# A change to a kernel

A Trainium2 kernel in Tile for eight cores. Each change is traced through the code before it is run; then its result is given, and at the end why.

## The inputs

From the reference program:

~~~python
kernel_name = 'mk_prb_d2_jaxref_r4_18b752'
~~~

The reference program's inputs, by name, type and shape, before any split over the cores:

~~~text
L0_attn_x: bfloat16 [8, 512, 256]
L0_attn_W_DKV: bfloat16 [256, 64]
L0_attn_W_UK: bfloat16 [64, 256]
L0_attn_W_UV: bfloat16 [64, 256]
L0_attn_W_UQ: bfloat16 [256, 256]
L0_attn_W_O: bfloat16 [256, 256]
L0_ffn_w1_w: bfloat16 [1024, 256]
L0_ffn_w1_s: bfloat16 [1024]
L0_ffn_w2_w: bfloat16 [1024, 256]
L0_ffn_w2_s: bfloat16 [1024]
L0_ffn_h1_w: bfloat16 [1024, 1024]
L0_ffn_h1_s: bfloat16 [1024]
L0_ffn_h2_w: bfloat16 [1024, 1024]
L0_ffn_h2_s: bfloat16 [1024]
L0_ffn_w3_w: bfloat16 [256, 1024]
L0_ffn_w3_s: bfloat16 [256]
L1_attn_Wqkv: bfloat16 [768, 256]
L1_attn_Wout: bfloat16 [256, 256]
L1_attn_Wpos: bfloat16 [16, 4]
L1_attn_coeffs: bfloat16 [4, 101]
L1_ffn_controller: bfloat16 [256, 16, 4]
L1_ffn_f1: bfloat16 [256, 16, 4, 64]
L1_ffn_f2: bfloat16 [16, 4, 64, 256]
L1_ffn_bias: bfloat16 [16, 4, 64]
~~~

## The kernel

This version passes the check below. Parts that the changes do not touch are left out, as marked.

~~~python
import numpy as np
import ml_dtypes
import concourse.bass as bass
import concourse.tile as tile
from concourse import mybir
from concourse.replica_groups import get_cc_xor_peer_info
BF = mybir.dt.bfloat16
F32 = mybir.dt.float32
I32 = mybir.dt.int32
A = mybir.ActivationFunctionType
OP = mybir.AluOpType
AX = mybir.AxisListType
_SHIFT = 20.0
_SUM_MIN = 1e-25
_SUM_MAX = 1e30
_BIAS_MAX = 4.0
_BATCH = ("core_a", "core_b", "hbm")
def input_shard_spec():
    return {"L0_attn_x": (_BATCH, None, None)}
def _const_bf16():
    c = np.zeros((128, 128 + 128 + 1024 + 32), np.float32)
    p = np.arange(128)
    c[:, 0:128] = np.eye(128)
    c[:, 128:256] = (np.arange(128)[None, :] >= p[:, None])
    u = np.abs(np.arange(1024) - 511).astype(np.float32)
    idx = np.round((u / np.float32(511)) * np.float32(127))
    idx = np.clip(idx, 0, 127)
    c[:, 256:288] = (p[:, None] // 16 == np.arange(32)[None, :])
    c[:, 288:1312] = np.maximum(idx[None, :] - p[:, None], 0) * (p[:, None] < 101)
    return c.astype(ml_dtypes.bfloat16)
def _const_f32():
    p = np.arange(128)
    c = np.zeros((128, 24), np.float32)
    c[:, 0] = (p // 16) % 2 == 0
    c[:, 1] = (p // 16) % 2 == 1
    c[:, 2:18] = np.linspace(0.0, 1e-6, 16, dtype=np.float32)[None, :]
    for m in range(4):
        c[:, 18 + m] = (p // 16) % 4 == m
    c[:, 22] = p % 2 == 0
    c[:, 23] = 4.0 * (p % 2 == 1)
    return c
def kernel(tc: tile.TileContext, ins: dict, outs: list) -> None:
# ... lines 43 to 46 left out
    b_scr = nc.dram_tensor("b_scr", [16, 1024], F32)
    e_scr = nc.dram_tensor("e_scr", [16, 1024], BF)
    i_scr = nc.dram_tensor("i_scr", [32, 64, 256], BF)
# ... lines 50 to 56 left out
    ):
        with tc.block(schedule_with_timeline_sim=True):
            def load2(name, d, cols, eng=nc.sync):
                t = wp.tile([128, 2, cols], BF, name=name)
                eng.dma_start(t[:], d.rearrange("(a p) c -> p a c", p=128))
                return t
            def loadT(name, d, rows_, cols):
                t = wp.tile([128, cols // 128, rows_], BF, name=name)
                nc.sync.dma_start_transpose(t[:], d)
                return t
            warm = rp.tile([128, 512], BF, name="warm", tag="P", bufs=6)
            nc.vector.memset(warm[:], 0.0)
            wps = pmm.tile([128, 512], F32, name="mm", tag="mm")
            for _ in range(19):
                nc.tensor.matmul(wps[:], warm[:, 0:128], warm[:], start=True, stop=True)
            x_sb = ap.tile([128, 4, 256], BF, name="x_sb")
            nc.sync.dma_start(x_sb[:], ins["L0_attn_x"][:, :, :].rearrange("o (t p) d -> p (o t) d", p=128))
            ca = wp.tile([128, 288], BF, name="ca")
            nc.scalar.dma_start(ca[:], cb_d[:, 0:288])
            ident, causal, blk = ca[:, 0:128], ca[:, 128:256], ca[:, 256:288]
            cf = wp.tile([128, 24], F32, name="cf")
# ... lines 78 to 81 left out
            wuk = wp.tile([64, 256], BF, name="wuk")
            nc.scalar.dma_start(wuk[:], ins["L0_attn_W_UK"][:, :])
            wuv = wp.tile([64, 256], BF, name="wuv")
# ... lines 85 to 87 left out
            rows = wp.tile([64, 128], BF, name="rows")
# ... lines 89 to 93 left out
            coef = wp.tile([4, 101], BF, name="coef")
            nc.gpsimd.dma_start(coef[:], ins["L1_attn_coeffs"][:, :])
            wposT = wp.tile([4, 16], BF, name="wposT")
            nc.gpsimd.dma_start(wposT[:], ins["L1_attn_Wpos"][:, :].rearrange("h f -> f h"), allow_slow_non_contiguous=True)
            w3s = wp.tile([128, 256], BF, name="w3s")
            nc.gpsimd.dma_start(w3s[:], ins["L0_ffn_w3_s"][:].partition_broadcast(128))
            h1T = loadT("h1T", ins["L0_ffn_h1_w"][:, :], 1024, 1024)
            cm = wp.tile([128, 1024], BF, name="cm")
# ... lines 102 to 108 left out
            def mmt(shape, dt=F32):
                return pmm.tile(shape, dt, name="mm", tag="mm")
            nh = ap.tile([128, 4], F32, name="nh")
            nc.gpsimd.memset(nh[:], -0.5)
            def transpose4(src, dst, flipped=None):
                for c in range(2):
                    ps = mmt([128, 512], BF)
                    for t in range(4):
                        nc.tensor.transpose(ps[:, 128 * t : 128 * t + 128], src[:, t, 128 * c : 128 * c + 128], ident)
                    nc.vector.tensor_copy(dst[:, c, :], ps[:])
                    if flipped is not None:
                        nc.vector.tensor_copy(
                            flipped[:, c, :].rearrange("p (t k) -> p t k", t=4),
                            ps[:].rearrange("p (t k) -> p t k", t=4)[:, :, ::-1],
                        )
            rec = ap.tile([128, 128], F32, name="rec")
            cnt = ap.tile([128, 2], BF, name="cnt")
            def count_safe(layer):
                r = rec[:, 64 * layer : 64 * layer + 64]
                ok = rp.tile([128, 64], F32, name="ok", tag="ok", bufs=2)
                nc.vector.tensor_scalar(ok[:], r, 1.0 / _SUM_MAX, None, OP.is_ge)
                nc.vector.scalar_tensor_tensor(
                    ok[:], r, 1.0 / _SUM_MIN, ok[:], OP.is_le, OP.mult, accum_out=cnt[:, layer : layer + 1]
                )
            def unsafe_flag():
                ps = mmt([1, 1])
                nc.tensor.matmul(ps[:], cnt[:, 0:1], ones[:], start=True, stop=False)
                nc.tensor.matmul(ps[:], b_ok[:], ones[0:16, :], start=False, stop=False)
                nc.tensor.matmul(ps[:], cnt[:, 1:2], ones[:], start=False, stop=True)
                flag = ap.tile([1, 1], I32, name="flag")
                nc.vector.tensor_scalar(flag[:], ps[:], 2 * 8192 + 16 - 0.5, None, OP.is_lt)
                return flag
            def safe_attention(qT, keys, v_sb, ctx, causal_layer):
                band = wp.tile([128, 896], F32, name="band", tag="w1T")
                if causal_layer:
                    nc.gpsimd.memset(band[:, 0:384], 0.0)
                    nc.gpsimd.memset(band[:, 384:896], -1e30)
                    nc.vector.tensor_tensor(band[:, 384:512], causal, ident, OP.subtract)
                    nc.vector.tensor_scalar(band[:, 384:512], band[:, 384:512], -1e30, None, OP.mult)
                with tc.For_i(0, 4, 1) as qt:
                    qx = rp.tile([128, 2, 128], BF, name="qx", tag="t2", bufs=2)
                    nc.vector.tensor_copy(qx[:], qT[:, :, bass.ds(qt * 128, 128)])
                    for h in range(16):
                        c = h // 8
                        rows_, kx = keys(h)
                        if not causal_layer:
                            band = wp.tile([128, 896], F32, name="band", tag="w1T")
                            nc.sync.dma_start(band[:], bass.AP(b_scr, 1024 * h, [[1, 128], [1, 896]]))
                        sps = psc.tile([128, 2, 512], F32, name="sps", tag="sps")
                        nc.tensor.matmul(sps[:, 0, :], qx[rows_, c, :], kx, start=True, stop=True)
                        lgt = rp.tile([128, 512], F32, name="lgt", tag="th", bufs=2)
                        if causal_layer:
                            nc.vector.scalar_tensor_tensor(
                                lgt[:], sps[:, 0, :], 0.25, band[:, bass.ds(384 - qt * 128, 512)], OP.mult, OP.add
                            )
                        else:
                            for kt in range(4):
                                k_ = slice(128 * kt, 128 * kt + 128)
                                nc.vector.scalar_tensor_tensor(
                                    lgt[:, k_], sps[:, 0, k_], 0.25, band[:, bass.ds(384 - 128 * kt + qt * 128, 128)], OP.mult, OP.add
                                )
                        st = rp.tile([128, 4], F32, name="sst", tag="sst")
                        nc.vector.tensor_reduce(st[:, 0:1], lgt[:], AX.X, OP.max)
                        nc.vector.tensor_scalar(st[:, 1:2], st[:, 0:1], -1.0, None, OP.mult)
                        P = rp.tile([128, 512], BF, name="P", tag="P", bufs=6)
                        nc.scalar.activation(P[:], lgt[:], A.Exp, bias=st[:, 1:2], accum_out=st[:, 2:3])
                        nc.vector.reciprocal(st[:, 3:4], st[:, 2:3])
                        tps = mmt([128, 512], BF)
                        for kt in range(4):
                            nc.tensor.transpose(tps[:, 128 * kt : 128 * kt + 128], P[:, 128 * kt : 128 * kt + 128], ident)
                        PT = rp.tile([128, 512], BF, name="PT", tag="P", bufs=6)
                        nc.vector.tensor_copy(PT[:], tps[:])
                        ops = mmt([128, 16])
                        for kt in range(4):
                            nc.tensor.matmul(
                                ops[:], PT[:, 128 * kt : 128 * kt + 128], v_sb[:, kt, h, 0:16], start=kt == 0, stop=kt == 3
                            )
                        nc.vector.tensor_scalar(
                            ctx[:, bass.ds(qt, 1), 16 * h : 16 * h + 16].rearrange("p a d -> p (a d)"), ops[:], st[:, 3:4], None, OP.mult
                        )
            eps = wp.tile([128, 1], F32, name="eps")
            nc.gpsimd.memset(eps[:], 1e-5)
            shift = wp.tile([128, 1], F32, name="shift")
            nc.gpsimd.memset(shift[:], -_SHIFT)
            ones = wp.tile([128, 1], BF, name="ones")
            nc.gpsimd.memset(ones[:], 1.0)
            blkf = ap.tile([128, 8], F32, name="blkf")
            nc.vector.tensor_copy(blkf[:], blk[:, 0:8])
            sc = wp.tile([128, 64], F32, name="sc")
# ... lines 198 to 200 left out
            w1h = wp.tile([128, 8], F32, name="w1h")
            nc.vector.tensor_scalar(w1h[:], sc[:, 0:8], 0.5, None, OP.mult)
            s12 = wp.tile([128, 8], F32, name="s12")
            nc.vector.tensor_tensor(s12[:], w1h[:], sc[:, 8:16], OP.mult)
            h1s, h2s, ebias = sc[:, 16:24], sc[:, 24:32], sc[:, 32:64]
            xn0 = ap.tile([128, 4, 256], BF, name="xn0")
            xn0T = ap.tile([128, 2, 512], BF, name="xn0T")
            st0 = ap.tile([128, 4, 6], F32, name="st0")
            mv0 = ap.tile([128, 4, 2], F32, name="mv0")
            rs0 = ap.tile([128, 4], F32, name="rs0")
# ... lines 211 to 225 left out
            qT = ap.tile([128, 2, 512], BF, name="qT", bufs=2)
            kE = ap.tile([128, 2, 512], BF, name="kE")
            kO = ap.tile([128, 2, 512], BF, name="kO")
            v_sb = ap.tile([128, 4, 16, 17], BF, name="v_sb", bufs=2)
            nc.gpsimd.memset(v_sb[:, :, :, 16:17], 1.0)
            ckvT = ap.tile([64, 512], BF, name="ckvT")
# ... lines 232 to 235 left out
            def qk0(c):
                ps = mmt([128, 512])
                for a in range(2):
                    nc.tensor.matmul(ps[:], wuq[:, a, 128 * c : 128 * c + 128], xn0T[:, a, :], start=a == 0, stop=a == 1)
                nc.scalar.copy(qT[:, c, :], ps[:])
                ps = mmt([128, 512])
                nc.tensor.matmul(ps[:], wuk[:, 128 * c : 128 * c + 128], ckvT[:], start=True, stop=True)
                nc.scalar.activation(kE[:, c, :], ps[:], A.Copy, scale=maskE)
                nc.vector.tensor_scalar(kO[:, c, :], ps[:], maskO, None, OP.mult)
# ... lines 245 to 251 left out
            ctx = ap.tile([128, 4, 256], BF, name="ctx", bufs=2)
            def score(dst, qT, kx, rows_, c, kt, q0, W):
                nc.tensor.matmul(
                    dst, kx[rows_, c, 128 * kt : 128 * kt + 128], qT[rows_, c, q0 : q0 + W], start=True, stop=True
                )
            def keys0(h):
                r = 32 * (h % 8 // 2)
                return slice(r, r + 32), (kO if h % 2 else kE)[r : r + 32, h // 8, :]
            def pv(cps, P, v_sb, kt, q0, heads, g, qts, first, last):
                for n, i in enumerate(heads):
                    for qt in qts:
                        nc.tensor.matmul(
                            cps[:, qt, i, :],
                            P(n)[:, 128 * qt - q0 : 128 * qt - q0 + 128],
                            v_sb[:, kt, 4 * g + i, :],
                            start=first and n == 0 and qt == qts[0],
                            stop=last and n == len(heads) - 1 and qt == qts[-1],
                            skip_group_check=True,
                        )
            def scores4(qT, kE, kO, g, kt, q0, W):
                sps = psc.tile([128, 2, 2, 256], F32, name="sps", tag="sps")
                for par, kx in enumerate((kE, kO)):
                    for j in range(2):
                        r = 64 * (g % 2) + 32 * j
                        score(sps[:, j, par, 0:W], qT, kx, slice(r, r + 32), g // 2, kt, q0, W)
                P = rp.tile([128, 2, 2, 256], BF, name="P", tag="P", bufs=6)
                e = nc.scalar.activation(P[:, :, :, 0:W], sps[:, :, :, 0:W], A.Exp, bias=shift[:], scale=0.25)
                return P, e
            def scores2(qT, kx, g, kt, q0, W):
                sps = psc.tile([128, 2, 512], F32, name="sps", tag="sps")
                for j in range(2):
                    r = 64 * (g % 2) + 32 * j
                    score(sps[:, j, 0:W], qT, kx, slice(r, r + 32), g // 2, kt, q0, W)
                P = rp.tile([128, 2, 512], BF, name="P", tag="P", bufs=6)
                e = nc.scalar.activation(P[:, :, 0:W], sps[:, :, 0:W], A.Exp, bias=shift[:], scale=0.25)
                return P, e
            def behind(ins, other):
                tc.add_manual_dep(
                    ins.ins,
                    other.ins.name,
                    mybir.DependencyInfo(mybir.DependencyClass.NoSync, mybir.DependencyReason.DATA),
                    reason="order on the engine",
                )
            def finish_group(cps, g, rec, ctx):
                rg = rec[:, 16 * g : 16 * g + 16].rearrange("p (t r) -> p t r", t=4)
                nc.vector.reciprocal(rg, cps[:, :, :, 16])
                nc.vector.tensor_tensor(
                    ctx[:, :, 64 * g : 64 * g + 64].rearrange("p t (r d) -> p t r d", r=4),
                    cps[:, :, :, 0:16],
                    rg.unsqueeze(3).to_broadcast([128, 4, 4, 16]),
                    OP.mult,
                )
            state = {}
            def l0_front(g, kt):
                W = 512 - 128 * kt
                q0 = 128 * kt
                out_ = []
                if W <= 256:
                    P, e = scores4(qT, kE, kO, g, kt, q0, W)
                    diag = P[:, :, :, 0:128].rearrange("p j k q -> p (j k) q")
                    nc.vector.tensor_tensor(diag, diag, causal.unsqueeze(1).to_broadcast([128, 4, 128]), OP.mult)
                    out_.append((lambda n: P[:, n // 2, n % 2, :], range(4)))
                else:
                    for par, kx in enumerate((kE, kO)):
                        P, e = scores2(qT, kx, g, kt, q0, W)
                        diag = P[:, :, 0:128]
                        nc.vector.tensor_tensor(diag, diag, causal.unsqueeze(1).to_broadcast([128, 2, 128]), OP.mult)
                        out_.append((lambda n, P=P: P[:, n, :], (par, 2 + par)))
                state["exp"] = e
                return out_
            def l0_back(g, kt, parts):
                if kt == 0:
                    state["cps"] = pctx.tile([128, 4, 4, 17], F32, name="cps", tag="cps")
                for n, (P, heads) in enumerate(parts):
                    pv(state["cps"], P, v_sb, kt, 128 * kt, heads, g, range(kt, 4), kt == 0 and n == 0, kt == 3)
                if kt == 3:
                    finish_group(state["cps"], g, rec[:, 0:64], ctx)
            hT = ap.tile([128, 8, 512], BF, name="hT")
            u1 = ap.tile([128, 8, 512], BF, name="u1")
            g1 = u1
            g2 = ap.tile([128, 8, 512], BF, name="g2", tag="hT")
            def ffn_in(m):
                if m % 2:
                    pair = psc.tile([128, 2, 512], F32, name="sps", tag="sps")
                    pa, pb = pair[:, 0, :], pair[:, 1, :]
                else:
                    pa, pb = mmt([128, 512])[:], mmt([128, 512])[:]
                for w, p_ in ((w1T, pa), (w2T, pb)):
                    for a in range(2):
                        nc.tensor.matmul(p_, w[:, a, 128 * m : 128 * m + 128], xn0T[:, a, :], start=a == 0, stop=a == 1)
                th = rp.tile([128, 512], F32, name="th", tag="th", bufs=2)
                nc.scalar.activation(th[:], pa, A.Tanh, scale=w1h[:, m : m + 1])
                t2 = rp.tile([128, 512], F32, name="t2", tag="t2", bufs=2)
                nc.vector.scalar_tensor_tensor(t2[:], th[:], 1.0, pa, OP.add, OP.mult)
                nc.vector.scalar_tensor_tensor(hT[:, m, :], pb, s12[:, m : m + 1], t2[:], OP.mult, OP.mult)
            def ffn_h1(m):
                ps = mmt([128, 512])
                for a in range(8):
                    nc.tensor.matmul(ps[:], h1T[:, a, 128 * m : 128 * m + 128], hT[:, a, :], start=a == 0, stop=a == 7)
                nc.vector.tensor_scalar(u1[:, m, :], ps[:], h1s[:, m : m + 1], None, OP.mult)
            b_ok = wp.tile([16, 1], BF, name="b_ok")
            E = wp.tile([128, 16, 896], BF, name="E")
            At = wp.tile([101, 16], BF, name="At")
            e_sb = ap.tile([16, 1024], BF, name="e_sb", tag="xn1F")
            def bias_rows(i):
                psb = mmt([16, 512])
                nc.tensor.matmul(psb[:], At[:], cm[0:101, 512 * i : 512 * i + 512], start=True, stop=True)
                return psb
            def position_bias():
                psA = mmt([101, 16])
                nc.tensor.matmul(psA[:], coef[:], wposT[:], start=True, stop=True)
                nc.vector.tensor_scalar(At[:], psA[:], 1.0 / 127.0, None, OP.mult)
                lim = wp.tile([16, 2], F32, name="lim")
                for i in range(2):
                    ps = bias_rows(i)
                    e_ = e_sb[:, 512 * i : 512 * i + 512]
                    nc.vector.tensor_reduce(lim[:, i : i + 1], ps[:], AX.X, OP.max, apply_absolute_value=True)
                    tb = rp.tile([16, 512], BF, name="tb", tag="tb", bufs=1)
                    nc.scalar.activation(e_, ps[:], A.Exp)
                    nc.vector.tensor_scalar(tb[:], ps[:], cf[0:16, 23:24], None, OP.mult)
                    nc.vector.scalar_tensor_tensor(e_, e_, cf[0:16, 22:23], tb[:], OP.mult, OP.add)
                nc.vector.tensor_scalar(lim[:, 1:2], lim[:, 1:2], _BIAS_MAX, None, OP.is_le)
                nc.vector.scalar_tensor_tensor(b_ok[:], lim[:, 0:1], _BIAS_MAX, lim[:, 1:2], OP.is_le, OP.mult)
                nc.sync.dma_start(e_scr[:, :], e_sb[:])
                nc.sync.dma_start(E[:], bass.AP(e_scr, 0, [[1, 128], [1024, 16], [1, 896]]))
            def store_bias():
                b_sb = ap.tile([16, 1024], F32, name="b_sb", tag="x1")
                for i in range(2):
                    nc.vector.tensor_copy(b_sb[:, 512 * i : 512 * i + 512], bias_rows(i)[:])
                nc.sync.dma_start(b_scr[:, :], b_sb[:])
            def load_f1():
                return load2("f1", ins["L1_ffn_f1"][:, :, :, :].rearrange("d e s f -> d (e s f)"), 4096)
            f1_fast = load_f1()
            f2 = wp.tile([128, 32, 256], BF, name="f2")
# ... lines 386 to 388 left out
            wqk = wp.tile([128, 2, 512], BF, name="wqk")
# ... lines 390 to 397 left out
            quads = [(g, kt) for g in range(4) for kt in range(4)]
            parts = {}
            for m in range(8):
                ffn_in(m)
                if m == 1:
                    parts[0] = l0_front(*quads[0])
                if m == 3:
                    qk0(1)
                if m == 5:
                    parts[1] = l0_front(*quads[1])
                    l0_back(*quads[0], parts[0])
            for i in range(2, 17):
                if i < 16:
                    parts[i] = l0_front(*quads[i])
                l0_back(*quads[i - 1], parts[i - 1])
                if i >= 4 and i % 2 == 0:
                    ffn_h1(i // 2 - 2)
                if i == 4:
# ... lines 416 to 421 left out
            def turn_ctx(ctx):
                ctxT = ap.tile([128, 2, 512], BF, name="ctxT")
                transpose4(ctx, ctxT)
                return ctxT
            def ffn_h2(hf, ms):
                cols = slice(256 * hf, 256 * hf + 256)
                for m in ms:
                    ps = mmt([128, 256])
                    for a in range(8):
                        nc.tensor.matmul(ps[:], h2T[:, a, 128 * m : 128 * m + 128], g1[:, a, cols], start=a == 0, stop=a == 7)
                    state["gelu"] = nc.scalar.activation(g2[:, m, cols], ps[:], A.Gelu, scale=h2s[:, m : m + 1])
            class Layer1:
                def __init__(self, ctxT, f1):
                    self.ctxT, self.f1 = ctxT, f1
                    self.x1 = ap.tile([128, 4, 256], F32, name="x1")
                    self.xn1 = ap.tile([128, 4, 256], BF, name="xn1")
                    self.xn1T = ap.tile([128, 2, 512], BF, name="xn1T", tag="xn0T")
                    self.xn1F = ap.tile([128, 2, 512], BF, name="xn1F", tag="xn1F")
                    self.st = ap.tile([128, 4, 6], F32, name="st1")
                    self.mv = ap.tile([128, 4, 2], F32, name="mv1")
                    self.rs = ap.tile([128, 4], F32, name="rs1")
                    self.qT = ap.tile([128, 2, 512], BF, name="qT", bufs=2)
                    self.kM = ap.tile([128, 4, 2, 512], BF, name="kM")
                    self.v = ap.tile([128, 4, 16, 17], BF, name="v_sb", bufs=2)
                    nc.gpsimd.memset(self.v[:, :, :, 16:17], 1.0)
                    self.ctx = ap.tile([128, 4, 256], BF, name="ctx", bufs=2)
                    self.lg = ap.tile([64, 32, 16], F32, name="lg")
                    self.mx = ap.tile([64, 32], F32, name="mx")
                    self.perm = ap.tile([64, 512], BF, name="perm")
                    self.permT = ap.tile([128, 4, 64], BF, name="permT")
                    self.R = wp.tile([128, 4, 8, 64], BF, name="R", tag="w1T")
                    self.S = wp.tile([128, 4, 4, 128], BF, name="S", tag="w2T")
                    self.selT = None
                def norm(self, hf):
                    x1, xn1, st, mv, rs = self.x1, self.xn1, self.st, self.mv, self.rs
                    pr = mmt([128, 2, 256])
                    for i in range(2):
                        t = 2 * hf + i
                        ts_ = slice(128 * t, 128 * t + 128)
                        ps = pr[:, i, :]
                        for c in range(2):
                            nc.tensor.matmul(
                                ps, self.ctxT[:, c, ts_], wo[:, c, :], start=c == 0 and i == 0, stop=False, skip_group_check=True
                            )
                        for a in range(8):
                            nc.tensor.matmul(
                                ps, g2[:, a, ts_], w3x[:, a, :], start=False, stop=a == 7 and i == 1, skip_group_check=True
                            )
                        nc.vector.tensor_tensor(x1[:, t, :], ps, x_sb[:, t, :], OP.add)
                        nc.vector.bn_stats(st[:, t, :], x1[:, t, :])
                        nc.vector.bn_aggr(mv[:, t, :], st[:, t, :])
                        nc.vector.tensor_scalar(rs[:, t : t + 1], mv[:, t, 1:2], 1e-5, None, OP.add)
                        nc.gpsimd.tensor_tensor(rs[:, t : t + 1], rs[:, t : t + 1], nh[:, 0:1], OP.pow)
                        nc.vector.tensor_scalar(
                            xn1[:, t, :], x1[:, t, :], mv[:, t, 0:1], rs[:, t : t + 1], OP.subtract, OP.mult
                        )
                def turn(self, hf):
                    for i in range(2):
                        t = 2 * hf + i
                        ts_ = slice(128 * t, 128 * t + 128)
                        tp = mmt([128, 2, 128], BF)
                        for c in range(2):
                            nc.tensor.transpose(tp[:, c, :], self.xn1[:, t, 128 * c : 128 * c + 128], ident)
                        nc.scalar.copy(self.xn1T[:, :, ts_], tp[:])
                        nc.vector.tensor_copy(self.xn1F[:, :, ts_], tp[:, :, ::-1])
                def keys(self, h):
                    r = 64 * (h % 4 // 2)
                    return slice(r, r + 64), self.kM[r : r + 64, 2 * (h % 8 // 4) + h % 2, h // 8, :]
                def qkv(self, hf):
                    cols = slice(256 * hf, 256 * hf + 256)
                    for c in range(2):
                        ps = mmt([128, 2, 256])
                        for which in (1, 0):
                            o = 256 * which + 128 * c
                            for a in range(2):
                                nc.tensor.matmul(
                                    ps[:, which, :],
                                    wqk[:, a, o : o + 128],
                                    self.xn1T[:, a, cols],
                                    start=a == 0,
                                    stop=a == 1,
                                )
                        kT = rp.tile([128, 256], BF, name="kT", tag="kT", bufs=2)
                        nc.vector.tensor_copy(
                            kT[:].rearrange("p (t k) -> p t k", t=2), ps[:, 1, :].rearrange("p (t k) -> p t k", t=2)[:, :, ::-1]
                        )
                        for m in range(4):
                            nc.vector.tensor_scalar(self.kM[:, m, c, cols], kT[:], cf[:, 18 + m : 19 + m], None, OP.mult)
                        nc.scalar.copy(self.qT[:, c, cols], ps[:, 0, :])
                    ps = mmt([128, 2, 256])
                    for i in range(2):
                        t = 2 * hf + i
                        for a in range(2):
                            nc.tensor.matmul(
                                ps[:, i, :], self.xn1F[:, a, 128 * t : 128 * t + 128], wqkvT[:, a, 512:768], start=a == 0, stop=a == 1
                            )
                    nc.vector.tensor_copy(
                        self.v[:, 2 * hf : 2 * hf + 2, :, 0:16], ps[:].rearrange("p t (h d) -> p t h d", h=16)
                    )
                def choose(self, hf):
                    gs = slice(16 * hf, 16 * hf + 16)
                    lg, mx, perm, permT, R, S = self.lg, self.mx, self.perm, self.permT, self.R, self.S
                    ps = mmt([64, 256])
                    for a in range(2):
                        nc.tensor.matmul(
                            ps[:], ctrl[:, a, :], self.xn1T[:, a, 256 * hf : 256 * hf + 256], start=a == 0, stop=a == 1
                        )
                    nc.vector.tensor_tensor(
                        lg[:, gs, :],
                        ps[:].rearrange("e (g t) -> e g t", t=16),
                        cf[0:64, 2:18].unsqueeze(1).to_broadcast([64, 16, 16]),
                        OP.add,
                    )
                    nc.vector.tensor_reduce(mx[:, gs], lg[:, gs, :], AX.X, OP.max)
                    nc.vector.tensor_tensor(
                        perm[:, 256 * hf : 256 * hf + 256].rearrange("e (g t) -> e g t", t=16),
                        lg[:, gs, :],
                        mx[:, gs].unsqueeze(2).to_broadcast([64, 16, 16]),
                        OP.is_equal,
                    )
                    t2_ = slice(2 * hf, 2 * hf + 2)
                    psP = mmt([128, 2, 64], BF)
                    for i in range(2):
                        t = 2 * hf + i
                        nc.tensor.transpose(psP[:, i, :], perm[:, 128 * t : 128 * t + 128], ident[0:64, 0:64])
                    nc.vector.tensor_copy(permT[:, t2_, :], psP[:])
                    for g in range(8):
                        op = nc.gpsimd.tensor_scalar(
                            R[:, t2_, g, :], permT[:, t2_, :], blkf[:, g : g + 1], 0.0, OP.mult, OP.add
                        )
                    return op
                def gather(self, hf):
                    if self.selT is None:
                        self.selT = ap.tile([128, 2, 64, 32], BF, name="selT", tag="u1")
                    for t in (2 * hf, 2 * hf + 1):
                        for c in range(2):
                            ps = mmt([128, 8, 64])
                            nc.tensor.matmul(
                                ps[:], self.xn1[:, t, 128 * c : 128 * c + 128], self.R[:, t, :, :], start=True, stop=True
                            )
                            nc.vector.tensor_copy(
                                self.selT[:, c, :, 8 * t : 8 * t + 8], ps[:].rearrange("p g e -> p e g")
                            )
                    for t in (2 * hf, 2 * hf + 1):
                        ps = mmt([128, 4, 128], BF)
                        for q in range(4):
                            nc.tensor.transpose(
                                ps[:, q, :], self.R[:, t, 2 * q : 2 * q + 2, :].rearrange("p g e -> p (g e)"), ident
                            )
                        nc.vector.tensor_copy(self.S[:, t, :, :], ps[:])
                def experts_in(self, b):
                    if b == 0:
                        self.innerT = ap.tile([128, 32, 32], BF, name="innerT")
                    if b >= 0:
                        ps = mmt([128, 16, 32])
                        for pr in range(16):
                            for half in range(2):
                                es = 2 * (16 * b + pr) + half
                                for a in range(2):
                                    nc.tensor.matmul(
                                        ps[64 * half : 64 * half + 64, pr, :],
                                        self.f1[:, a, 64 * es : 64 * es + 64],
                                        self.selT[:, a, es, :],
                                        start=a == 0,
                                        stop=a == 1,
                                    )
                        tmp = rp.tile([128, 16, 32], BF, name="itmp", tag="itmp", bufs=2)
                        nc.vector.tensor_tensor(
                            tmp[:], ps[:], ebias[:, 16 * b : 16 * b + 16].unsqueeze(2).to_broadcast([128, 16, 32]), OP.add
                        )
                        nc.vector.tensor_scalar(self.innerT[:, 16 * b : 16 * b + 16, :], tmp[:], 0.0, None, OP.max)
                def experts_out(self, cp):
                    if cp == 0:
                        self.inter = ap.tile([128, 8, 2, 256], BF, name="inter", tag="u1")
                    inter = self.inter
                    if cp >= 0:
                        pst = [mmt([128, 2, 256]) for _ in range(2)]
                        for c2 in range(2):
                            for j in range(4):
                                for half in range(2):
                                    pr = 4 * (2 * cp + c2) + j
                                    nc.tensor.matmul(
                                        pst[half][32 * j : 32 * j + 32, c2, :],
                                        self.innerT[64 * half : 64 * half + 64, pr, :],
                                        f2[64 * half : 64 * half + 64, pr, :],
                                        start=True,
                                        stop=True,
                                        skip_group_check=True,
                                    )
                        for half in range(2):
                            nc.vector.tensor_copy(inter[:, 2 * cp : 2 * cp + 2, half, :], pst[half][:])
                    if cp % 2 == 0:
                        return
                    if cp == 1:
                        self.inter2 = wp.tile([128, 16, 256], BF, name="inter2", tag="f1")
                    hf = cp // 2
                    iv = i_scr[:, :, :].rearrange("g (c j h) d -> j g c h d", c=8, j=4)
                    for j in range(4):
                        nc.sync.dma_start(iv[j, :, 4 * hf : 4 * hf + 4], inter[32 * j : 32 * j + 32, 4 * hf : 4 * hf + 4, :, :])
                    for gp in range(2):
                        p0 = 64 * gp + 32 * hf
                        nc.sync.dma_start(
                            self.inter2[p0 : p0 + 32, :, :],
                            i_scr[:, :, :].rearrange("(n a) e d -> a e n d", a=2)[gp, 32 * hf : 32 * hf + 32],
                        )
                def scatter(self, h):
                    if h == 0:
                        self.ctxT = ap.tile([128, 2, 512], BF, name="ctxT")
                        self.fin = [mmt([128, 2, 256]) for _ in range(2)]
                    for t in (2 * h, 2 * h + 1):
                        for q in range(4):
                            nc.tensor.matmul(
                                self.fin[t // 2][:, t % 2, :],
                                self.S[:, t, q, :],
                                self.inter2[:, 4 * t + q, :],
                                start=t % 2 == 0 and q == 0,
                                stop=False,
                                skip_group_check=True,
                            )
                def out_project(self, c):
                    ps = mmt([128, 512], BF)
                    for t in range(4):
                        nc.tensor.transpose(ps[:, 128 * t : 128 * t + 128], self.ctx[:, t, 128 * c : 128 * c + 128], ident)
                    nc.vector.tensor_copy(self.ctxT[:, c, :], ps[:])
                    for t in range(4):
                        nc.tensor.matmul(
                            self.fin[t // 2][:, t % 2, :],
                            self.ctxT[:, c, 128 * t : 128 * t + 128],
                            woutT[:, c, :],
                            start=False,
                            stop=c == 1 and t % 2 == 1,
                            skip_group_check=True,
                        )
                def result(self):
                    for t in range(2):
                        nc.vector.tensor_tensor(
                            res[:, 2 * t : 2 * t + 2, :], self.fin[t][:], self.x1[:, 2 * t : 2 * t + 2, :], OP.add
                        )
                def scored(self, dst, g, kt, q0, W, pars, after=None):
                    sps = psc.tile([128, 2, len(pars), W], F32, name="sps", tag="sps")
                    off = 384 - 128 * kt + q0
                    for n, par in enumerate(pars):
                        for j in range(2):
                            rows_, kx = self.keys(4 * g + 2 * j + par)
                            nc.tensor.matmul(
                                sps[:, j, n, :],
                                kx[:, 128 * kt : 128 * kt + 128],
                                self.qT[rows_, g // 2, q0 : q0 + W],
                                start=n == 0,
                                stop=par == 0,
                                skip_group_check=True,
                            )
                    if 1 in pars:
                        for j in range(2):
                            nc.tensor.matmul(
                                sps[:, j, 0, :],
                                ident,
                                E[:, 4 * g + 2 * j + 1, off : off + W],
                                start=False,
                                stop=True,
                                skip_group_check=True,
                            )
                    e = nc.scalar.activation(dst, sps[:, :, ::-1, :], A.Exp, bias=shift[:], scale=0.25)
                    if after is not None:
                        behind(e, after)
                    if 0 in pars:
                        d0 = dst[:, :, 0, :]
                        nc.vector.tensor_tensor(d0, d0, E[:, 4 * g : 4 * g + 3 : 2, off : off + W], OP.mult)
                def early(self, g, kt, after):
                    self.scored(
                        paa[:, g, kt, :, :].rearrange("p (j a) q -> p j a q", j=2), g, kt, 0, 256, (1, 0), after
                    )
                def front(self, g, kt):
                    if kt < 2:
                        P = rp.tile([128, 2, 2, 256], BF, name="P", tag="P", bufs=6)
                        self.scored(P[:], g, kt, 256, 256, (1, 0))
                        return [(lambda n: P[:, n // 2, n % 2, :], range(4))]
                    out_ = []
                    for par in (0, 1):
                        P = rp.tile([128, 2, 1, 512], BF, name="P", tag="P", bufs=6)
                        self.scored(P[:], g, kt, 0, 512, (par,))
                        out_.append((lambda n, P=P: P[:, n, 0, :], (par, 2 + par)))
                    return out_
                def back(self, g, kt, parts):
                    if kt == 0:
                        self.cps = pctx.tile([128, 4, 4, 17], F32, name="cps", tag="cps")
                        for k in range(2):
                            pv(self.cps, lambda n: paa[:, g, k, n, :], self.v, k, 0, range(4), g, range(2), k == 0, False)
                    for P, heads in parts:
                        if kt < 2:
                            pv(self.cps, P, self.v, kt, 256, heads, g, range(2, 4), False, False)
                        else:
                            pv(self.cps, P, self.v, kt, 0, heads, g, range(4), False, kt == 3)
                    if kt == 3:
                        finish_group(self.cps, g, rec[:, 64:128], self.ctx)
            res = ap.tile([128, 4, 256], BF, name="res", tag="xn0")
            paa = wp.tile([128, 4, 2, 4, 256], BF, name="paa", tag="h1T")
            l1 = Layer1(turn_ctx(ctx), f1_fast)
            ffn_h2(0, range(8))
            l1.norm(0)
# ... lines 722 to 734 left out
            l1.qkv(1)
            l1.early(2, 0, last_gelu)
            l1.early(2, 1, last_gelu)
            pool_op = l1.choose(1)
            l1.early(3, 0, last_gelu)
            l1.early(3, 1, last_gelu)
            units = [(g, kt) for g in range(4) for kt in range(4)]
            between = {
                0: [lambda: l1.gather(0)],
                1: [lambda: l1.gather(1)],
                2: [lambda: l1.experts_in(0)],
                3: [lambda: l1.experts_in(1)],
                4: [lambda: l1.experts_out(0)],
                5: [lambda: l1.experts_out(1)],
                6: [lambda: l1.experts_out(2)],
                7: [lambda: l1.experts_out(3)],
                14: [lambda: l1.scatter(0), lambda: l1.scatter(1)],
                15: [lambda: l1.out_project(0)],
            }
            for i in range(17):
                if i < 16:
                    parts[i] = l1.front(*units[i])
                if i:
                    l1.back(*units[i - 1], parts[i - 1])
                for step in between.get(i, ()):
                    step()
            l1.out_project(1)
            l1.result()
            count_safe(1)
            flag = unsafe_flag()
            every = wp.tile([128, 4, 8, 256], BF, name="every", tag="h2T")
            for t in range(4):
# ... lines 767 to 769 left out
        with tc.If(unsafe > 0, preferred_fallthrough_block=False):
            ctx_s = ap.tile([128, 4, 256], BF, name="ctx", bufs=2)
            safe_attention(qT, keys0, v_sb, ctx_s, True)
            store_bias()
            again = Layer1(turn_ctx(ctx_s), load_f1())
            for hf in range(2):
                again.norm(hf)
                again.turn(hf)
                again.qkv(hf)
                again.choose(hf)
                again.gather(hf)
            safe_attention(again.qT, again.keys, again.v, again.ctx, False)
            for b in range(2):
                again.experts_in(b)
            for cp in range(4):
                again.experts_out(cp)
            for h in range(2):
                again.scatter(h)
            for c in range(2):
                again.out_project(c)
            again.result()
        lands = [every[:, t, :, :] for t in range(4)]
        with tc.collective(replica_groups=[list(range(8))], shared_outs=[every[:]], sems=4) as cc:
            for arm in tc.SwitchCoreId([mybir.EngineType.Pool]):
                rank = arm.logical % 8
                base = arm.logical - rank
                if rank:
                    to = get_cc_xor_peer_info(arm.logical, rank, node_id_4=arm.node_id_4)
                    for t in range(4):
# ... lines 799 to 805 left out
                        )
                else:
                    cc.wait_entry_barrier(synchronizes=[every[:]])
                    total = sum(
# ... lines 810 to 818 left out
~~~

## The check

Each version is built for the chip and then run in the instruction-level simulator with its race detector on. The run must end, and the outputs must be finite and agree with the reference within bounds. A version can fail by a data race, a semaphore race, a deadlock, NaN or inf, wrong values, a read of memory that it has not written, or a refusal by the build. The simulator fills memory that was never written with NaN and refuses most reads of bytes that still belong to an earlier tile. Tile gives a tile its slot at its first write; tiles of one tag take their slots in the order in which the code first writes them, while other ready work may be reordered; a deadlock over slots is found when the kernel is built.

## Change 1, to the kernel above

~~~diff
--- before.py
+++ after.py
@@ -550,41 +550,37 @@
                             R[:, t2_, g, :], permT[:, t2_, :], blkf[:, g : g + 1], 0.0, OP.mult, OP.add
                         )
                     return op
-                def gather(self, hf):
+                def gather(self, t, c):
                     if self.selT is None:
                         self.selT = ap.tile([128, 2, 64, 32], BF, name="selT", tag="u1")
-                    for t in (2 * hf, 2 * hf + 1):
-                        for c in range(2):
-                            ps = mmt([128, 8, 64])
-                            nc.tensor.matmul(
-                                ps[:], self.xn1[:, t, 128 * c : 128 * c + 128], self.R[:, t, :, :], start=True, stop=True
-                            )
-                            nc.vector.tensor_copy(
-                                self.selT[:, c, :, 8 * t : 8 * t + 8], ps[:].rearrange("p g e -> p e g")
-                            )
-                    for t in (2 * hf, 2 * hf + 1):
-                        ps = mmt([128, 4, 128], BF)
-                        for q in range(4):
-                            nc.tensor.transpose(
-                                ps[:, q, :], self.R[:, t, 2 * q : 2 * q + 2, :].rearrange("p g e -> p (g e)"), ident
-                            )
-                        nc.vector.tensor_copy(self.S[:, t, :, :], ps[:])
-                def experts_in(self, b):
-                    if b == 0:
+                    ps = mmt([128, 8, 64])
+                    nc.tensor.matmul(ps[:], self.xn1[:, t, 128 * c : 128 * c + 128], self.R[:, t, :, :], start=True, stop=True)
+                    nc.vector.tensor_copy(self.selT[:, c, :, 8 * t : 8 * t + 8], ps[:].rearrange("p g e -> p e g"))
+                def spread(self, t):
+                    ps = mmt([128, 4, 128], BF)
+                    for q in range(4):
+                        nc.tensor.transpose(
+                            ps[:, q, :], self.R[:, t, 2 * q : 2 * q + 2, :].rearrange("p g e -> p (g e)"), ident
+                        )
+                    nc.vector.tensor_copy(self.S[:, t, :, :], ps[:])
+                def experts_in(self, b, q):
+                    if b == 0 and q == 0:
                         self.innerT = ap.tile([128, 32, 32], BF, name="innerT")
-                    if b >= 0:
-                        ps = mmt([128, 16, 32])
-                        for pr in range(16):
-                            for half in range(2):
-                                es = 2 * (16 * b + pr) + half
-                                for a in range(2):
-                                    nc.tensor.matmul(
-                                        ps[64 * half : 64 * half + 64, pr, :],
-                                        self.f1[:, a, 64 * es : 64 * es + 64],
-                                        self.selT[:, a, es, :],
-                                        start=a == 0,
-                                        stop=a == 1,
-                                    )
+                    if q == 0:
+                        self.pin = mmt([128, 16, 32])
+                    ps = self.pin
+                    for pr in range(4 * q, 4 * q + 4):
+                        for half in range(2):
+                            es = 2 * (16 * b + pr) + half
+                            for a in range(2):
+                                nc.tensor.matmul(
+                                    ps[64 * half : 64 * half + 64, pr, :],
+                                    self.f1[:, a, 64 * es : 64 * es + 64],
+                                    self.selT[:, a, es, :],
+                                    start=a == 0,
+                                    stop=a == 1,
+                                )
+                    if q == 3:
                         tmp = rp.tile([128, 16, 32], BF, name="itmp", tag="itmp", bufs=2)
                         nc.vector.tensor_tensor(
                             tmp[:], ps[:], ebias[:, 16 * b : 16 * b + 16].unsqueeze(2).to_broadcast([128, 16, 32]), OP.add
@@ -624,20 +620,31 @@
                             self.inter2[p0 : p0 + 32, :, :],
                             i_scr[:, :, :].rearrange("(n a) e d -> a e n d", a=2)[gp, 32 * hf : 32 * hf + 32],
                         )
-                def scatter(self, h):
-                    if h == 0:
+                def moe_steps(self):
+                    for hf in range(2):
+                        for t in (2 * hf, 2 * hf + 1):
+                            for c in range(2):
+                                yield lambda t=t, c=c: self.gather(t, c)
+                    for b in range(2):
+                        for q in range(4):
+                            yield lambda b=b, q=q: self.experts_in(b, q)
+                    for cp in range(4):
+                        yield lambda cp=cp: self.experts_out(cp)
+                    for t in range(4):
+                        yield lambda t=t: self.spread(t)
+                def scatter(self, t):
+                    if t == 0:
                         self.ctxT = ap.tile([128, 2, 512], BF, name="ctxT")
                         self.fin = [mmt([128, 2, 256]) for _ in range(2)]
-                    for t in (2 * h, 2 * h + 1):
-                        for q in range(4):
-                            nc.tensor.matmul(
-                                self.fin[t // 2][:, t % 2, :],
-                                self.S[:, t, q, :],
-                                self.inter2[:, 4 * t + q, :],
-                                start=t % 2 == 0 and q == 0,
-                                stop=False,
-                                skip_group_check=True,
-                            )
+                    for q in range(4):
+                        nc.tensor.matmul(
+                            self.fin[t // 2][:, t % 2, :],
+                            self.S[:, t, q, :],
+                            self.inter2[:, 4 * t + q, :],
+                            start=t % 2 == 0 and q == 0,
+                            stop=False,
+                            skip_group_check=True,
+                        )
                 def out_project(self, c):
                     ps = mmt([128, 512], BF)
                     for t in range(4):
@@ -691,28 +698,24 @@
                     self.scored(
                         paa[:, g, kt, :, :].rearrange("p (j a) q -> p j a q", j=2), g, kt, 0, 256, (1, 0), after
                     )
-                def front(self, g, kt):
+                def front(self, g, kt, par):
                     if kt < 2:
                         P = rp.tile([128, 2, 2, 256], BF, name="P", tag="P", bufs=6)
                         self.scored(P[:], g, kt, 256, 256, (1, 0))
-                        return [(lambda n: P[:, n // 2, n % 2, :], range(4))]
-                    out_ = []
-                    for par in (0, 1):
-                        P = rp.tile([128, 2, 1, 512], BF, name="P", tag="P", bufs=6)
-                        self.scored(P[:], g, kt, 0, 512, (par,))
-                        out_.append((lambda n, P=P: P[:, n, 0, :], (par, 2 + par)))
-                    return out_
-                def back(self, g, kt, parts):
+                        return lambda n: P[:, n // 2, n % 2, :]
+                    P = rp.tile([128, 2, 1, 512], BF, name="P", tag="P", bufs=6)
+                    self.scored(P[:], g, kt, 0, 512, (par,))
+                    return lambda n: P[:, n, 0, :]
+                def back(self, g, kt, par, P):
                     if kt == 0:
                         self.cps = pctx.tile([128, 4, 4, 17], F32, name="cps", tag="cps")
                         for k in range(2):
                             pv(self.cps, lambda n: paa[:, g, k, n, :], self.v, k, 0, range(4), g, range(2), k == 0, False)
-                    for P, heads in parts:
-                        if kt < 2:
-                            pv(self.cps, P, self.v, kt, 256, heads, g, range(2, 4), False, False)
-                        else:
-                            pv(self.cps, P, self.v, kt, 0, heads, g, range(4), False, kt == 3)
-                    if kt == 3:
+                    if kt < 2:
+                        pv(self.cps, P, self.v, kt, 256, range(4), g, range(2, 4), False, False)
+                    else:
+                        pv(self.cps, P, self.v, kt, 0, (par, 2 + par), g, range(4), False, kt == 3 and par == 1)
+                    if kt == 3 and par == 1:
                         finish_group(self.cps, g, rec[:, 64:128], self.ctx)
             res = ap.tile([128, 4, 256], BF, name="res", tag="xn0")
             paa = wp.tile([128, 4, 2, 4, 256], BF, name="paa", tag="h1T")
@@ -738,26 +741,20 @@
             pool_op = l1.choose(1)
             l1.early(3, 0, last_gelu)
             l1.early(3, 1, last_gelu)
-            units = [(g, kt) for g in range(4) for kt in range(4)]
-            between = {
-                0: [lambda: l1.gather(0)],
-                1: [lambda: l1.gather(1)],
-                2: [lambda: l1.experts_in(0)],
-                3: [lambda: l1.experts_in(1)],
-                4: [lambda: l1.experts_out(0)],
-                5: [lambda: l1.experts_out(1)],
-                6: [lambda: l1.experts_out(2)],
-                7: [lambda: l1.experts_out(3)],
-                14: [lambda: l1.scatter(0), lambda: l1.scatter(1)],
-                15: [lambda: l1.out_project(0)],
-            }
-            for i in range(17):
-                if i < 16:
-                    parts[i] = l1.front(*units[i])
+            units = [(g, kt, par) for g in range(4) for kt in range(4) for par in (1, 0)[: 1 + kt // 2][::-1]]
+            steps = l1.moe_steps()
+            for i, u in enumerate(units):
+                parts[u] = l1.front(*u)
                 if i:
-                    l1.back(*units[i - 1], parts[i - 1])
-                for step in between.get(i, ()):
-                    step()
+                    l1.back(*units[i - 1], parts[units[i - 1]])
+                for _ in range(2 if i < 10 else 1):
+                    step = next(steps, None)
+                    if step:
+                        step()
+            for t in range(4):
+                l1.scatter(t)
+            l1.out_project(0)
+            l1.back(*units[-1], parts[units[-1]])
             l1.out_project(1)
             l1.result()
             count_safe(1)
@@ -777,14 +774,11 @@
                 again.turn(hf)
                 again.qkv(hf)
                 again.choose(hf)
-                again.gather(hf)
+            for step in again.moe_steps():
+                step()
             safe_attention(again.qT, again.keys, again.v, again.ctx, False)
-            for b in range(2):
-                again.experts_in(b)
-            for cp in range(4):
-                again.experts_out(cp)
-            for h in range(2):
-                again.scatter(h)
+            for t in range(4):
+                again.scatter(t)
             for c in range(2):
                 again.out_project(c)
             again.result()
~~~

### Trace

1. Hunks in order.
 - `gather(t, c)` now makes one selT block (tag "u1") per call. The S transposes move to `spread(t)` (mm tag, S on tag "w2T", reads R on "w1T").
 - `experts_in(b, q)` does four of 16 pairs per call, into `self.pin`, an mm tile kept over four calls. The bias and max run at `q == 3`.
 - `moe_steps` is a generator of lambdas.
 - `scatter(t)` works per t; `fin` and `ctxT` are made at t == 0.
 - `front` and `back` take `par`, with one P tile per call.
 - The main loop is rebuilt over (g, kt, par) units. Scatter and out_project(0) come after the loop and before the last `back`.
 - The fallback runs all MoE steps before the second `safe_attention`.

2. Units. `(1, 0)[: 1 + kt // 2][::-1]` gives (1,) for kt 0 and 1, and (0, 1) for kt 2 and 3. That is 6 units per g, 24 in all. Unit 0 is (0,0,1), unit 5 is (0,3,1), unit 6 is (1,0,1) and unit 23 is (3,3,1). For kt < 2, `par` is ignored: `scored` gets (1, 0) and `pv` gets `range(4)`, so all four heads are covered once. For kt ≥ 2, heads are (0,2) then (1,3), as before.

3. Is each `back` run exactly once? At trip i the loop runs `l1.back(*units[i - 1], ...)`, so trips 1 to 23 cover units 0 to 22, and `l1.back(*units[-1], ...)` covers 23. Each reads `parts[u]` stored by an earlier `front`. Integer keys left from layer 0 cannot match a tuple. The returned lambda closes over that call's own P, so a later front cannot rebind it.

4. Context accumulation. cps is 4·4·17·4 = 1088 bytes, inside one 2 KiB bank. `start` is true only for k == 0, n == 0, qt == 0 of the paa pass, in the unit with kt 0. The Trainium skill's PSUM page says such a start clears the bits of the whole bank in the written quadrants. All later matmuls lack it, so a column's first write overwrites and its later ones add. Does splitting kt 2 and 3 insert another start? Both calls pass `first=False`, so none. `stop` now comes only for par 1; that page says `last_mm` has no observable effect. `finish_group` runs at kt 3, par 1, when kt 3, par 0 has been issued one unit earlier and is a dependency through cps. The next cps is made at unit 6's back, trip 7, after unit 5's back at trip 6.

5. Steps. Gather gives 2·2·2 = 8, experts_in 8, experts_out 4, spread 4: 24 in total. Trips 0 to 9 take two each, 20 steps; trips 10 to 13 take the four spreads; from 14, `next(steps, None)` yields None and `if step` skips. So gathers fill trips 0–3, experts_in 4–7, experts_out 8–9, spread 10–13. Nothing is left undone before `scatter(0)`. Do the lambdas see late-bound loop variables? `t=t, c=c`, `b=b, q=q`, `cp=cp` and `t=t` bind them.

6. selT. Experts read `self.selT[:, a, es, :]`, all 32 columns (8 per t) for both a. Gather writes `selT[:, c, :, 8 * t : 8 * t + 8]` for t 0..3 and c 0..1, all before the first experts_in step. Coverage is complete. R for t 2,3 comes from `choose(1)`, before the loop.

7. The held `pin`. [128,16,32] fp32 is 2048 bytes, one bank. Call q writes pairs 4q..4q+3; four calls write 0..15 on both 64-partition halves. Each column group is `start` at a == 0, then a == 1 immediately in code; the start of a later group clears bits but leaves finished data, as the PSUM page states. Score and PV matmuls between calls go to psc and pctx tiles, other banks. The read `tmp[:], ps[:]` at q == 3 follows all writes through the tile dependency. For b = 1, q = 0 makes a new pin, so `es` from 32 upward does not land in the first one.

8. Could holding pin starve the mm tag? In trips 4 to 7 the only mm requests are the two pins. The first is released after its q == 3 add, which waits for matmuls earlier in code. experts_out then wants two tiles at once, as before. The pool's buffer count is in left-out lines, yet the peak demand does not grow: pin is one tile, and fin plus an out_project tile is the same three.

9. `innerT` is made at b == 0, q == 0 and first written at q == 3; halves 0:16 and 16:32 are both written before experts_out(0) reads pairs 0..7. The retained `tensor_scalar` to innerT sits in the q == 3 body.

10. Tag chains. "u1": layer's u1, selT, inter; inter's first write in experts_out(0) follows all selT readers in code. "f1": f1's readers are all in experts_in, and inter2's first write is at cp 1. "w2T": S is written only at trips 10–13; its first read is in scatter, after the loop. No older tile's reader follows a newer tile's write.

11. Scatter. fin[0] gets t 0 and 1, fin[1] gets t 2 and 3; `start` only at even t, q 0, so odd t overwrites cleared columns of the same 2 KiB bank. out_project(0) adds after both. It reads ctx columns 0:128, groups 0 and 1, finished at back of units 5 and 11. Groups 2 and 3 occupy 128:256, finished at units 17 and 23; out_project(1) comes after the last back. The new ctxT is first written in out_project(0), long after `norm` read the old one. Does finish_group(3) wait on out_project(0)'s transposes? At most one way, as those do not need unit 23.

12. Fallback. The second `safe_attention` writes `band` on "w1T" inside its loop, while R occupies that tag. A spread left after it would be fatal. `moe_steps` ends with all four spreads, and the complete sequence runs before `safe_attention(again.qT, ...)`, so R has no reader left. Its other tags are t2, th, sps, sst, P and mm; inter2 ("f1") and S ("w2T") survive it to scatter. pin is released before the loop. All of selT's columns come after both `choose` calls.

13. i_scr. The layout of writes and reads in experts_out is unchanged, and inter2 reads still follow the four j writes of the same hf. Space: no tile was added or enlarged. Operands are the same kinds in the same memories.

14. Weighing. No place yields a fault. The riskiest new access is pin's partial writes spread over four units, closed by `if q == 3:` guarding its only read; next is R against band, closed by the spreads inside `moe_steps`. Left-out lines (pool sizes, lines 722–734) are not judged. The forecast is that the version passes.

Verdict before the run: it passes the check (chance of passing: 92 in 100).

### Result

The version passed the check.

## Why change 1 passed

A near version deadlocked:

~~~text
concourse.bass_interp.DeadlockException: Deadlock detected!
Tile band_2690 (needed by I-2676, BassTileLoopBlock from kernel.py::148) is waiting for a slot of tag 'w1T' of pool 'wts' (bufs=1); all of that tag's slots are held by R_2491.
If the tiles on a line above must be live at the same time, raise bufs= for their tag or give some of them another tag.
Core 0, ins I-3140, InstMatmult from kernel.py::557 deadlocked waiting for instruction I-3133, InstMatmult from kernel.py::183 to start in instruction I-3140
Core 0, ins I-3141, InstTensorCopy from kernel.py::558 deadlocked waiting for instruction I-3140, InstMatmult from kernel.py::557 to complete in instruction I-3141
[cut]
~~~

From that version to this one:

~~~diff
--- before.py
+++ after.py
@@ -775,7 +775,7 @@
                 again.qkv(hf)
                 again.choose(hf)
-            safe_attention(again.qT, again.keys, again.v, again.ctx, False)
             for step in again.moe_steps():
                 step()
+            safe_attention(again.qT, again.keys, again.v, again.ctx, False)
             for t in range(4):
                 again.scatter(t)
~~~

The place where this change could most easily have broken is the fallback, where the build must give slots to R and `band` in one tag. R is declared with `tag="w1T"`, and `safe_attention` declares `band` with the same tag; for the second call the tile is made inside the `tc.For_i` body. The message gives that tag `bufs=1`, so `band` gets its slot only once every reader of R is done.

R's readers are the matmul in `gather` and the transposes in `spread`. In the passing version `for step in again.moe_steps():` runs all eight gathers and four spreads before `safe_attention(again.qT, again.keys, again.v, again.ctx, False)`.

The near version called `safe_attention` first. Its message says `band_2690`, needed by the loop block, waits for a slot of 'w1T' held by `R_2491`. A matmul, I-3140, then waits for matmul I-3133 to start; by their line numbers (557, 558 and 183) these are a gather matmul, followed by its `nc.vector.tensor_copy` (I-3141), and the matmul into `ops` inside the loop. R cannot be released until the gathers run, and they stand behind the loop. The rule, one-tag slot sharing with release after the last access, is in the message and in Tile's slot rules.

On a chip. No chip run of this version is shown, and a pass in the simulator leaves that open.

The trace in hindsight. The forecast was right, and step 12 decided it: it named R against `band` on "w1T" and closed it by the complete sequence before `safe_attention`. The near run confirms the order matters, with the gathers as well as the spreads left behind the loop.

Step 8 holds: the old loop also held the two `fin` tiles and one out_project tile, so the peak of three did not grow. Its pool count rested on left-out lines; the pass settles that doubt. Step 14 miscounts: trips 0 to 9 take two steps each, so the four calls on one pin fall in two units (trips 4 and 5, then 6 and 7), not four. Its conclusion stands, since the only read is still at `q == 3`.

To carry over. When steps of a fallback are reordered around a loop that makes a tile in a one-buffer tag, check that every reader of the tag's earlier tile is issued before the loop.
